# A change to a kernel

A Trainium2 kernel in raw Bass. Each change is traced through the code before it is run; then its result is given, and at the end why.

## The inputs

From the reference program:

~~~python
kernel_name = 'mk_seq_postln_d1_jaxref_r4_a7640d'
_drawn_inputs = setup_inputs
def setup_inputs(seed: int=0):
    np.random.seed(seed)
    _w = jnp.asarray
    def _L0_attn_setup():
        import jax, jax.numpy as jnp
        import numpy as np
        B, S, D, H = (2, 512, 512, 16)
        HD = D // H
        key = jax.random.key(seed)
        kx, kq, kk, kv, ko = jax.random.split(key, 5)
        scale = 1.0 / np.sqrt(D)
        return {'x': jax.random.normal(kx, (B, S, D), dtype=jnp.float32), 'wq': jax.random.normal(kq, (D, D), dtype=jnp.float32) * scale, 'wk': jax.random.normal(kk, (D, D), dtype=jnp.float32) * scale, 'wv': jax.random.normal(kv, (D, D), dtype=jnp.float32) * scale, 'wo': jax.random.normal(ko, (D, D), dtype=jnp.float32) * scale}
    _L0_attn_in = _L0_attn_setup()
    def _L0_ffn_setup():
        import jax, jax.numpy as jnp
        import numpy as np
        RANK = 64
        SCALING = 1.0 / RANK
        TEMPERATURE = 1.0
        key = jax.random.key(seed)
        k_x, k_a, k_b, k_w = jax.random.split(key, 4)
        B_, S, D = (4, 512, 512)
        E, R, O = (8, RANK, 512)
        x = jax.random.normal(k_x, (B_, S, D), dtype=jnp.float32)
        A = jax.random.normal(k_a, (E, R, D), dtype=jnp.float32) * (1.0 / np.sqrt(D))
        Bw = jax.random.normal(k_b, (E, O, R), dtype=jnp.float32) * 0.02
        Wr = jax.random.normal(k_w, (E, D), dtype=jnp.float32) * (1.0 / np.sqrt(D))
        br = jnp.zeros((E,), dtype=jnp.float32)
        return {'x': x, 'A': A, 'B': Bw, 'Wr': Wr, 'br': br}
    _L0_ffn_in = _L0_ffn_setup()
    _d = {'L0_attn_x': _L0_attn_in['x'], 'L0_attn_wq': _L0_attn_in['wq'], 'L0_attn_wk': _L0_attn_in['wk'], 'L0_attn_wv': _L0_attn_in['wv'], 'L0_attn_wo': _L0_attn_in['wo'], 'L0_ffn_A': _L0_ffn_in['A'], 'L0_ffn_B': _L0_ffn_in['B'], 'L0_ffn_Wr': _L0_ffn_in['Wr'], 'L0_ffn_br': _L0_ffn_in['br']}
    _x0 = _d['L0_attn_x']
    _d['L0_attn_x'] = jax.random.normal(jax.random.fold_in(jax.random.key(seed), 1), (4, 1024, 512), dtype=_x0.dtype)
    del _x0
    return _d
def setup_inputs(seed=0):
    import zlib
    import numpy as np
    out = dict(_drawn_inputs(seed))
    spreads = {'L0_ffn_br': (0.0, 0.8)}
    factors = {'L0_ffn_A': 8.0, 'L0_ffn_B': 8.0, 'L0_ffn_Wr': 8.0}
    for name, (base, spread) in spreads.items():
        noise = np.random.default_rng([zlib.crc32(name.encode()), seed]).standard_normal(out[name].shape)
        drawn = base * np.exp(spread * noise) if base else spread * noise
        out[name] = jnp.asarray(drawn.astype(out[name].dtype))
    for name, factor in factors.items():
        out[name] = (out[name] * factor).astype(out[name].dtype)
    return out
~~~

## The kernel

This version passes the check below. Parts that the changes do not touch are left out, as marked.

~~~python
from contextlib import ExitStack
import concourse.bass as bass
from concourse import mybir
def build_attention_lora_moe_block(nc, xT, x, wqT, wkT, wvT, woT, aT, bT, wrT, br, out):
    f32, f32r = mybir.dt.float32, mybir.dt.float32r
    ALU, ACT, AX = mybir.AluOpType, mybir.ActivationFunctionType, mybir.AxisListType
    D, TOK = xT.shape
    B, S, _ = x.shape
    E = br.shape[1]
    R = aT.shape[1] // E
    HD = 32
    H = D // HD
    KT = D // 128
    KB = S // 128
    PAIRS = H // 2
    QUADS = H // 4
    UNITS = 2 * KB
    HALVES = 2 * UNITS
    SLOTS = B * PAIRS
    LAST = SLOTS - 1
    MAXES = 4 * KB
    ADDS = UNITS - 2
    KS = 3 * HD + 2
    NP, NMX = 6, 3
    LEAD = 4
    MAX_AHEAD = MAXES + 2 * LEAD
    MAX_AT = 26
    EPS, SCALING = 1e-5, 1.0 / R
    K_HI, K_LO, Q_HI, Q_LO = range(4)
    QK_OF = ((0, 0), (0, 1), (1, 0), (1, 1))
    SLICES = 2 * QUADS
    CHUNKS = {"qk": KT, "v": KT, "o": KT, "part": KT - 1, "h": KT, "z": KT, "t1": 1, "t2": 1, "lg": 1, "den": 1}
    COST = {"qk": 13, "v": 13, "t1": 8, "t2": 8}
    def cost(kind):
        return COST.get(kind, 16)
    def qks(b, first, n):
        return [("qk", 16 * b + first + m) for m in range(n)]
    def tiles(kind, b, first, n):
        return [(kind, KB * b + first + m) for m in range(n)]
    def expert_pieces(b, fill):
        fill = list(fill)
        some = [len(fill) * (n + 1) // (KB + 2) - len(fill) * n // (KB + 2) for n in range(KB + 2)]
        def take(n):
            return [fill.pop(0) for _ in range(some[n])]
        at = KB * b
        pieces = [("t1", at)] + take(0) + [("lg", at), ("h", at), ("t1", at + 1)] + take(1) + [("t2", at)]
        for t in range(KB):
            if t + 1 < KB:
                pieces += [("lg", at + t + 1), ("h", at + t + 1)]
            pieces += ([("z", at + t)] if t + 1 < KB else [])
            if t + 2 < KB:
                pieces.append(("t1", at + t + 2))
            if t + 1 < KB:
                pieces.append(("t2", at + t + 1))
            pieces += take(t + 2)
        return pieces + fill + [("z", at + KB - 1)]
    def spread(pieces, rooms):
        size = [cost(kind) * CHUNKS[kind] for kind, _ in pieces]
        total, spent, out, n = sum(size), 0, [], 0
        for room in range(len(rooms)):
            out.append([])
            until = total * sum(rooms[:room + 1]) / sum(rooms)
            while n < len(pieces) and (room + 1 == len(rooms) or spent + size[n] / 2 <= until):
                out[-1].append(pieces[n])
                spent += size[n]
                n += 1
        return out
    PLAN, FROM, SPLIT_AT = {}, {}, {}
    for batch in range(B):
        at, final = PAIRS * batch, batch + 1 == B
        if batch == 0:
            PLAN[at], PLAN[at + 1], PLAN[at + 2] = qks(0, 7, 3), qks(0, 10, 3), qks(0, 13, 3)
            PLAN[at + 3], FROM[at + 3] = qks(1, 0, 1), 25
            for n in range(3):
                PLAN[at + 4 + n] = qks(1, 1 + 5 * n, 5)
            PLAN[at + 7] = tiles("v", 1, 0, 4)
        else:
            PLAN[at] = tiles("v", batch, 4, 4) + tiles("o", batch - 1, 0, 2)
            PLAN[at + 1] = tiles("o", batch - 1, 2, 6)
            fill = qks(batch + 1, 0, 13) if not final else []
            for n, pieces in enumerate(spread(expert_pieces(batch - 1, fill), [1] * 5)):
                PLAN[at + 2 + n] = pieces
            PLAN[at + 7] = tiles("part", 0, 0, 6) if final else qks(batch + 1, 13, 3) + tiles("v", batch + 1, 0, 4)
        if not final:
            SPLIT_AT[batch + 1] = at + (1 if batch else 3)
    OPENING = qks(0, 0, 4) + tiles("v", 0, 0, 8) + qks(0, 4, 1) + [("max_t", 0)] + qks(0, 5, 2)
    EARLY, left = {}, MAXES
    for kind, n in tiles("v", 0, 3, 5) + qks(0, 4, 1):
        for c in range(CHUNKS[kind]):
            EARLY[kind, n, c] = min(left, 1 + (c != 1))
            left -= EARLY[kind, n, c]
    AT, ENDS = {}, {}
    ORDER = [piece for piece in OPENING if piece[0] != "max_t"]
    for s in range(SLOTS):
        chunks = [(kind, n, c) for kind, n in PLAN[s] for c in range(CHUNKS[kind])]
        begin, spent, total = FROM.get(s, 0), 0, sum(cost(kind) for kind, _, _ in chunks)
        for kind, n, c in chunks:
            half = HALVES * s + begin + int((HALVES - begin) * (spent + cost(kind) / 2) / total)
            AT.setdefault(half, []).append((kind, n, c))
            if c + 1 == CHUNKS[kind]:
                ENDS.setdefault(half, []).append((kind, n))
            spent += cost(kind)
        ORDER += PLAN[s]
    ITEMS, made = {}, MAXES
    for half in range(HALVES * SLOTS):
        until = half + 1 + MAX_AHEAD if half >= HALVES else MAXES + (half + 1) * MAX_AHEAD // HALVES
        ITEMS[half] = range(made, min(until, MAXES * SLOTS))
        made = max(made, min(until, MAXES * SLOTS))
    def second(s):
        return s % 2 == 1 and (s < PAIRS - 1 or s > PAIRS * (B - 1))
    def den_at(s):
        return 10 if second(s) != second(s - 1) or s % PAIRS == 2 else 6
    TURN, turn = {}, 0
    for g in range(MAXES):
        TURN[g], turn = turn, turn + 1
    TURN["max_t", 0], turn = turn, turn + 1
    for half in range(HALVES * SLOTS):
        s, h = divmod(half, HALVES)
        for g in ITEMS[half]:
            TURN[g], turn = turn, turn + 1
        if h == MAX_AT and s < LAST:
            TURN["max_t", s + 1], turn = turn, turn + 1
        if s and h == den_at(s):
            TURN["den", s - 1], turn = turn, turn + 1
    TURNS = turn
    FIRST = KB * (B - 1)
    CLOSING = [("part", KB - 2), ("den", LAST), ("part", KB - 1)] + [("o", FIRST + t) for t in range(KB)]
    CLOSING += [("t1", FIRST), ("lg", FIRST), ("h", FIRST), ("t1", FIRST + 1), ("lg", FIRST + 1)]
    for t in range(KB):
        CLOSING.append(("t2", FIRST + t))
        if t + 1 < KB:
            CLOSING.append(("h", FIRST + t + 1))
        if t + 2 < KB:
            CLOSING.append(("t1", FIRST + t + 2))
        CLOSING.append(("z", FIRST + t))
        if t + 2 < KB:
            CLOSING.append(("lg", FIRST + t + 2))
    NORM, NORMS = {}, []
    for batch in range(B):
        for kind in ("o", "z"):
# ... lines 141 to 146 left out
    def ends(half, kind):
        return [n for k, n in ENDS.get(half, ()) if k == kind]
    ctx = ExitStack()
    with ctx:
        def sb(name, shape, dt=f32):
            return ctx.enter_context(nc.sbuf_tensor(name, shape, dt))
        def twins(name, shape):
            with nc.sbuf_tensor(name + "_f", shape, f32) as plain:
                pass
            return plain, sb(name, shape, f32r)
        def ps(name):
            return ctx.enter_context(nc.psum_tensor(name, [128, 512], f32))
        def sem(name):
            return ctx.enter_context(nc.semaphore(name))
        qk_d = nc.dram_tensor("qk_parts", (B, 4, D, S), f32).ap()
        wqk_d = nc.dram_tensor("wqk_parts", (SLICES, 128, 2, KT * 128), f32).ap()
        wv_d = nc.dram_tensor("wv_parts", (128, 2, KT, D), f32).ap()
        den_d = nc.dram_tensor("den_parts", (SLOTS, 4, 512), f32).ap()
# ... lines 165 to 168 left out
        xT_f, xT_s = twins("xT_s", [128, 2, KT, S])
# ... lines 170 to 173 left out
        pv_s, den_s, spread_s = sb("pv_s", [128, 2, 512]), sb("den_s", [128, 512]), sb("spread_s", [128, 16])
        r = sb("r", [128, KB, D])
        yT, hm, hmT = sb("yT", [128, D]), sb("hm", [128, E * R]), sb("hmT", [128, E * R])
        mxc, mm = sb("mxc", [128, 2, MAXES]), sb("mm", [128, 2, KB])
        mrow = sb("mrow", [2 * KB, 2, 128], f32r)
        ident, ones, rank = sb("ident", [128, 128]), sb("ones", [128, 32]), sb("rank", [128, E])
# ... lines 180 to 185 left out
        sc, mx, w = [ps(f"sc{i}") for i in range(2)], [ps(f"mx{i}") for i in range(NMX)], [ps(f"w{i}") for i in range(2)]
# ... lines 187 to 194 left out
        qk_ready, hi_done, lo_done, qk_stored = sem("qk_ready"), sem("hi_done"), sem("lo_done"), [sem(f"qk_stored{i}") for i in range(2)]
        v_ready, v_done = sem("v_ready"), sem("v_done")
        loaded0, loaded1 = [sem(f"loaded0_{i}") for i in range(3)], [sem(f"loaded1_{i}") for i in range(2)]
        m_loaded = sem("m_loaded")
        mx_ready, mx_done, comb_done = sem("mx_ready"), sem("mx_done"), sem("comb_done")
        mt_ready, mhi_done = sem("mt_ready"), sem("mhi_done")
# ... lines 201 to 210 left out
        out_done, out_stored = sem("out_done"), sem("out_stored")
        FREED_BY = {"qk": lo_done, "v": v_done, "o": o_added, "part": part_added, "h": hm_done, "z": z_added, "t1": yT_done,
                    "t2": hmT_done, "lg": lg_copied}
        BANK, BEFORE = {}, {}
        for n, piece in enumerate(ORDER):
            BANK[piece], BEFORE[piece] = w[n % 2], ORDER[n - 2] if n > 1 else None
        ring = [w[len(ORDER) % 2], mx[0], mx[1], mx[2], sc[0], sc[1], w[1 - len(ORDER) % 2]]
        for n, piece in enumerate(CLOSING):
            late = CLOSING[n - 7] if n > 6 else ORDER[-2] if n == 0 else ORDER[-1] if n == 6 else None
            BANK["last", piece], BEFORE["last", piece] = ring[n % 7], late
        def stack(q, i):
            return (stack0[:, q % 3, :, :], stack1[:, q % 2, :, :])[i]
        def tokens(tensor, b, t, n):
            return tensor.rearrange("b s d -> (b s) d")[S * b + 128 * t:S * b + 128 * (t + n), :] \
                .rearrange("(t p) d -> p t d", p=128)
        x_tail = xT_f[:, 0, :, :].rearrange("p k (a d) -> p (k a) d", d=D)
        att_flat = attT[:, :, :].rearrange("p k t -> p (k t)")
        def sums(s):
            if not second(s):
                return Psum[:, :, :]
            if s < PAIRS:
                return r[:, 0:4, :].rearrange("p (i a) d -> p i (a d)", i=2)
            return xT_f[:, 1, 0:2, :]
        def raw_slice(j):
            g, kind = j // 2, j % 2
            return r[:, KT * kind:KT * kind + KT, 128 * g:128 * g + 128]
        def slice_parts(j):
            if j < 2:
                return [wqk_s[:, j, n, :, :] for n in range(2)]
            return [att_flat[:, 512 * j:512 * j + 512].bitcast(f32r).rearrange("p (k n) -> p k n", n=128), raw_slice(j).bitcast(f32r)]
        def res(b):
            return x_tail if b + 1 == B else r[:, :, :]
        def den_half(s):
            return HALVES * (s + 1) + den_at(s + 1)
        def norm_half(s):
            return HALVES * (s + 2) + 4 if s % PAIRS == 0 else den_half(s) + 8
        def adds_until(v):
            p, k = divmod(v, UNITS)
            return ADDS * p + (k if k < 2 else k - 2) + 1
        CONSTS = 4 + 3 + E
        block = ctx.enter_context(nc.Block())
        @block.sync
        def _(sp):
            xT_v = xT.rearrange("(k p) t -> p k t", p=128)
            def load_x(b, c):
                sp.dma_start(xT_f[:, 1, :, 512 * c:512 * c + 512],
                             xT_v[:, :, S * b + 512 * c:S * b + 512 * c + 512]).then_inc(x_loaded[c], 16)
            def load_res(b):
                if b + 1 == B:
                    sp.wait_ge(qk_ready, 16 * B)
                    sp.wait_ge(v_ready, KB * B)
                elif b:
                    sp.wait_ge(out_stored, 64 * b)
                else:
                    sp.wait_ge(den_done, PAIRS - 2)
                sp.dma_start(res(b), tokens(x, b, 0, KB)).then_inc(r_loaded, 16)
            def load_raw(part):
                for kind, source in enumerate((wqT, wkT)):
                    sp.dma_start(r[:, KT * kind:KT * kind + KT, part], source.rearrange("(k p) n -> p k n", p=128)[:, :, part]) \
                        .then_inc(rest_raw, 16)
            def store_slice(j):
                sp.wait_ge(slice_lo, j + 1)
                for n, half in enumerate(slice_parts(j)):
                    sp.dma_start(wqk_d[j, :, n, :].rearrange("p (k n) -> p k n", n=128), half.bitcast(f32)).then_inc(slices_stored, 16)
            def load_weights(j):
                sp.wait_ge(qk_ready, 2 * (j - 1))
                if j < SLICES:
                    sp.wait_ge(slices_stored, 32 * SLICES)
                sp.dma_start(wqk_s[:, j % 2, :, :, :].bitcast(f32).rearrange("p a k n -> p (a k n)"),
                             wqk_d[j % SLICES].rearrange("p a n -> p (a n)")).then_inc(wqk_loaded[j % 2], 16)
            def load_ab(b):
                sp.wait_ge(v_ready, KB * (b + 1))
                if b == 1:
                    sp.wait_ge(wv_stored, 16)
                for s, d in ((a_s, aT), (b_s, bT)):
                    sp.dma_start(s, d.rearrange("(k p) n -> p k n", p=128)).then_inc(ab_loaded, 16)
            def load_wv(b):
                sp.wait_ge(z_ready, KB * (b - 1))
                sp.dma_start(wide[:, :, :, :].bitcast(f32), wv_d).then_inc(wv_loaded, 16)
            def store_qk(n):
                b, g, (kind, c) = n // 16, n % 16 // 4, QK_OF[n % 4]
                hi = (Q_HI, K_HI)[kind]
                sp.wait_ge(lo_done, n + 1)
                sp.dma_start(qk_d[b, hi:hi + 2, 128 * g:128 * g + 128, 512 * c:512 * c + 512].rearrange("l d t -> d l t"),
                             split[:, n % 2, :, :].bitcast(f32)).then_inc(qk_stored[n % 2], 16)
            def load_stack(q, i):
                b, h = q // PAIRS, 2 * (q % PAIRS) + i
                for stored in qk_stored:
                    sp.wait_ge(stored, 16 * (2 * (q // 2) + 2))
                free = q - (3, 2)[i]
                if free >= 0:
                    sp.wait_ge(sc_ready, HALVES * (free + 1))
                for n, (k_part, q_part) in enumerate(((K_HI, Q_HI), (K_LO, Q_HI), (K_HI, Q_LO))):
                    sp.dma_start(stack(q, i)[HD * n:HD * n + HD, :, :].bitcast(f32),
                                 qk_d[b, k_part:q_part + 1:q_part - k_part, HD * h:HD * h + HD, :].rearrange("s d t -> d s t")) \
                        .then_inc((loaded0[q % 3], loaded1[q % 2])[i], 16)
            def load_max(q):
                sp.wait_ge(mx_done, TURN["max_t", q] + 1)
                for i in range(2):
                    for a in range(2):
                        sp.dma_start(stack(q, i)[3 * HD + a:3 * HD + a + 1, 1, :].bitcast(f32).rearrange("a (r t) -> a r t", t=128),
                                     mrow[KB * i:KB * i + KB, a, :].bitcast(f32)).then_inc(m_loaded, 16)
            def spread_den(s):
                sp.wait_ge(mx_done, TURN["den", s] + 1)
                if s:
                    sp.wait_ge(rec_done, s)
                for j in range(4):
                    sp.dma_start(spread_s[HD * j:HD * j + HD, :], den_s[HD * j:HD * j + 1, :].rearrange("a (r t) -> a r t", t=16)) \
                        .then_inc(den_spread, 16)
            def store_rec(s):
                sp.wait_ge(rec_done, s + 1)
                sp.dma_start(den_d[s].rearrange("j (r t) -> (j r) t", t=16), spread_s[:, :]).then_inc(rec_stored, 16)
            def load_rden(s):
                sp.wait_ge(rec_stored, 16 * (s + 1))
                for j in range(4):
                    sp.dma_start(den_s[HD * j:HD * j + HD, :], den_d[s, j:j + 1, :].to_broadcast([HD, 512])).then_inc(rden_loaded, 16)
            def store(b, t, n=2):
                sp.wait_ge(out_done, KB * b + t + n)
                sp.dma_start(tokens(out, b, t, n), res(b)[:, t:t + n, :]).then_inc(out_stored, 16)
# ... lines 330 to 384 left out
        def _(pool):
            pool.memset(ident[:, :], 0.0).then_inc(ident_zero, 1)
            pool.wait_ge(ident_zero, 1)
            pool.affine_select(out=ident[:, :], in_=ident[:, :], compare_op=ALU.not_equal, fill=1.0,
# ... lines 389 to 394 left out
            pool.dma_start(b_s, wvT.rearrange("(k p) n -> p k n", p=128)).then_inc(wv_raw, 16)
            pool.wait_ge(qk_ready, 5)
            for s, d in ((wo_s, woT), (wr_s, wrT)):
                pool.dma_start(s[:, :, :], d.rearrange("(k p) n -> p k n", p=128)).then_inc(tail_loaded, 16)
            pool.dma_start(br_s[:, :], br.to_broadcast([128, E])).then_inc(tail_loaded, 16)
            def add(s, k):
                unit, i = UNITS * s + k, k % 2
                pool.wait_ge(exp_done, 2 * unit + 2)
                if k < 4:
                    if k == 2:
# ... lines 405 to 409 left out
                        if s == PAIRS * (B - 1) + 1:
                            pool.wait_ge(qk_ready, 16 * B)
                            pool.wait_ge(v_ready, KB * B)
                    pool.tensor_tensor(sums(s)[:, i, :], P[:, (unit - 2) % NP, :], P[:, unit % NP, :], ALU.add).then_inc(add_done, 1)
                else:
                    pool.wait_ge(add_done, ADDS * s + k - 3)
                    pool.tensor_tensor(sums(s)[:, i, :], sums(s)[:, i, :], P[:, unit % NP, :], ALU.add).then_inc(add_done, 1)
            def deviation(group):
                first, n = NORMS[group]
                g = slice(first, first + n)
                pool.wait_ge(mv_done, group + 1)
                if group:
                    pool.wait_ge(nmr_done, group)
                pool.tensor_tensor(ve[:, 0:n], mv[:, g, 1], eps_s[:, 0:n], ALU.add).then_inc(dev_step, 1)
                pool.tensor_tensor(nmean[:, 0:n], mv[:, g, 0], mone[:, 0:n], ALU.mult).then_inc(dev_step, 1)
                pool.wait_ge(dev_step, 3 * group + 2)
                pool.tensor_tensor(rstd[:, g], ve[:, 0:n], mhalf[:, 0:n], ALU.pow).then_inc(dev_step, 1)
                pool.wait_ge(dev_step, 3 * group + 3)
                pool.tensor_tensor(nmr[:, g], nmean[:, 0:n], rstd[:, g], ALU.mult).then_inc(nmr_done, 1)
# ... lines 429 to 445 left out
            for half in range(HALVES * SLOTS):
# ... lines 447 to 455 left out
                if h % 2 and h >= 4:
                    add(s, h // 2)
                    added += 1
            for group in range(NORM["o", FIRST], len(NORMS)):
                deviation(group)
        @block.tensor
        def _(pe):
            def begin(piece, last):
                late = BEFORE["last", piece] if last else BEFORE[piece]
                if late and late[0] == "den":
                    pe.wait_ge(rec_done, LAST + 4)
                elif late:
                    pe.wait_ge(FREED_BY[late[0]], late[1] + 1)
                return BANK["last", piece] if last else BANK[piece]
            def three(bank, weights, moving, kt):
                for n, (i, j) in enumerate(((0, 0), (0, 1), (1, 0))):
                    done = pe.matmul(bank[:, :], weights[i], moving[j], start=(kt == 0 and n == 0), stop=(kt == KT - 1 and n == 2))
                return done
            def qk(n, kt, bank):
                (kind, c), j, b = QK_OF[n % 4], n // 2, n // 16
                if b == 0 or kt == 0:
                    pe.wait_ge(x_lo, 2 * KT * b + KT * c + (KT if b else kt + 1))
                if kt == 0 and n % 2 == 0:
                    if j < 2:
# ... lines 480 to 484 left out
                if kt == KT - 1:
                    done.then_inc(qk_ready, 1)
            def v(n, kt, bank):
                b, kb = divmod(n, KB)
                if kt == 0:
                    pe.wait_ge(x_lo, 2 * KT * b + KT * (kb // 4 + 1))
                    if b > 1:
                        pe.wait_ge(wv_loaded, 16 * (b - 1))
                if n == 0:
                    pe.wait_ge(wv_lo, kt + 1)
                done = three(bank, [xT_s[:, i, kt, 128 * kb:128 * kb + 128] for i in range(2)], [wide[:, i, kt, :] for i in range(2)], kt)
                if kt == KT - 1:
                    done.then_inc(v_ready, 1)
            def o(n, kt, bank, only=False):
                t = n % KB
                if kt == 0 and n == 0:
                    pe.wait_ge(tail_loaded, 48)
                if t == 0:
                    pe.wait_ge(norm_done, 2 * PAIRS * (n // KB + 1))
                done = pe.matmul(bank[:, :], attT[:, kt, 128 * t:128 * t + 128], wo_s[:, kt, :],
                                 start=(kt == 0 or only), stop=(kt == KT - 1))
                if kt == KT - 1:
                    done.then_inc(o_ready, 1)
            def part(t, kt, bank):
                if t == 0 and kt == 0:
                    pe.wait_ge(norm_done, 2 * (SLOTS - 2))
                done = pe.matmul(bank[:, :], attT[:, kt, 128 * t:128 * t + 128], wo_s[:, kt, :],
                                 start=(kt == 0), stop=(kt == KT - 2))
                if kt == KT - 2:
                    done.then_inc(part_ready, 1)
            def t1(n, _, bank):
                pe.wait_ge(y_done, n + 1)
                for kt in range(KT):
                    done = pe.transpose(bank[:, 128 * kt:128 * kt + 128], res(n // KB)[:, n % KB, 128 * kt:128 * kt + 128], ident[:, :])
                done.then_inc(t1_ready, 1)
            def lg(n, _, bank):
                pe.wait_ge(yT_done, n + 1)
                for kt in range(KT):
                    done = pe.matmul(bank[:, 0:E], yT[:, 128 * kt:128 * kt + 128], wr_s[:, kt, :], start=(kt == 0), stop=(kt == KT - 1))
                done.then_inc(lg_ready, 1)
            def h(n, kt, bank):
                if kt == 0:
                    pe.wait_ge(yT_done, n + 1)
                    pe.wait_ge(ab_loaded, 32 * min(n // KB + 1, B - 1))
                done = pe.matmul(bank[:, :], yT[:, 128 * kt:128 * kt + 128], a_s[:, kt, :], start=(kt == 0), stop=(kt == KT - 1))
                if kt == KT - 1:
                    done.then_inc(h_ready, 1)
            def t2(n, _, bank):
                pe.wait_ge(hm_done, n + 1)
                for kt in range(KT):
                    done = pe.transpose(bank[:, 128 * kt:128 * kt + 128], hm[:, 128 * kt:128 * kt + 128], ident[:, :])
                done.then_inc(t2_ready, 1)
            def z(n, kt, bank):
                if kt == 0:
                    pe.wait_ge(hmT_done, n + 1)
                done = pe.matmul(bank[:, :], hmT[:, 128 * kt:128 * kt + 128], b_s[:, kt, :], start=(kt == 0), stop=(kt == KT - 1))
                if kt == KT - 1:
                    done.then_inc(z_ready, 1)
            def den(s, _, bank=None):
                if bank is None:
                    bank = mx[TURN["den", s] % NMX]
                    pe.wait_ge(mx_done, TURN["den", s] - NMX + 1)
                pe.wait_ge(add_done, ADDS * (s + 1))
                for c in range(2):
                    for i in range(2):
                        at = HD * (2 * c + i)
                        done = pe.matmul(bank[at:at + HD, :], ones[:, :], sums(s)[:, i, 512 * c:512 * c + 512],
                                         start=True, stop=True)
                done.then_inc(den_done, 1)
            def max_t(q):
                pe.wait_ge(comb_done, q + 1)
                turn = TURN["max_t", q]
                pe.wait_ge(mx_done, turn - NMX + 1)
                pe.transpose(mx[turn % NMX][0:2 * KB, 0:128], mm[:, :, :].rearrange("p i a -> p (i a)"), ident[:, :]).then_inc(mt_ready, 1)
            KIND = {"qk": qk, "v": v, "o": o, "part": part, "t1": t1, "lg": lg, "h": h, "t2": t2, "z": z, "den": den}
            def max_item(g):
                q, m = divmod(g, MAXES)
                i, qb, c = m // (2 * KB), m // 2 % KB, m % 2
                if m % (2 * KB) == 0:
                    pe.wait_ge((loaded0[q % 3], loaded1[q % 2])[i], 48 * (q // (3, 2)[i] + 1))
                if TURN[g] >= NMX:
                    pe.wait_ge(mx_done, TURN[g] - NMX + 1)
                pe.matmul(mx[TURN[g] % NMX][:, :], stack(q, i)[0:3 * HD, 1, 128 * qb:128 * qb + 128],
                          stack(q, i)[0:3 * HD, 0, 512 * c:512 * c + 512], start=True, stop=True).then_inc(mx_ready, 1)
            def score(unit, c):
                s, k = divmod(unit, UNITS)
                kb, i = k // 2, k % 2
                if k == 0 and c == 0:
                    pe.wait_ge(m_loaded, 64 * (s + 1))
                if unit:
                    pe.wait_ge(exp_done, 2 * unit + c - 1)
                pe.matmul(sc[c][:, :], stack(s, i)[0:KS, 0, 128 * kb:128 * kb + 128],
                          stack(s, i)[0:KS, 1, 512 * c:512 * c + 512], start=True, stop=True).then_inc(sc_ready, 1)
            def out_block(s, kb):
                pe.wait_ge(exp_done, 2 * (UNITS * s + 2 * kb + 2))
                if s % PAIRS == 0:
                    pe.wait_ge(v_done, KB * (s // PAIRS) + kb + 1)
                if kb == 0 and s:
                    pe.wait_ge(pv_copied, s)
                for c in range(2):
                    for i in range(2):
                        at, head = HD * (2 * c + i), 2 * (s % PAIRS) + i
                        done = pe.matmul(pv[at:at + HD, :], V[:, kb, HD * head:HD * head + HD],
                                         P[:, (UNITS * s + 2 * kb + i) % NP, 512 * c:512 * c + 512],
                                         start=(kb == 0), stop=(kb == KB - 1))
                done.then_inc(pv_done, 1)
            pe.wait_ge(const_ready, CONSTS)
            early = iter(range(MAXES))
            for piece in OPENING:
# ... lines 594 to 598 left out
                for c in range(CHUNKS[kind]):
                    KIND[kind](n, c, bank)
                    for _ in range(EARLY.get((kind, n, c), 0)):
                        max_item(next(early))
            for half in range(HALVES * SLOTS):
                unit, c = divmod(half, 2)
                s, k = divmod(unit, UNITS)
                score(unit, c)
                for g in ITEMS[half]:
                    max_item(g)
                if half % HALVES == MAX_AT and s < LAST:
                    max_t(s + 1)
                if s and half % HALVES == den_at(s):
                    den(s - 1, 0)
                if c == 1 and k == 1 and s:
                    out_block(s - 1, KB - 1)
                if c == 1 and k % 2 == 1 and k >= 3:
                    out_block(s, (k - 3) // 2)
                for kind, n, chunk in AT.get(half, ()):
                    bank = begin((kind, n), False) if chunk == 0 else BANK[kind, n]
                    KIND[kind](n, chunk, bank)
            out_block(LAST, KB - 1)
            pe.wait_ge(exp_done, 2 * UNITS * SLOTS)
            pe.wait_ge(mx_done, TURNS)
            for piece in CLOSING:
                kind, n = piece
                bank = begin(piece, True)
                if kind == "o":
                    o(n, KT - 1, bank, True)
                else:
                    for c in range(CHUNKS[kind]):
                        KIND[kind](n, c, bank)
        @block.scalar
        def _(act):
            for kind, source in enumerate((wqT, wkT)):
                act.dma_start(r[:, KT * kind:KT * kind + KT, 0:128], source.rearrange("(k p) n -> p k n", p=128)[:, :, 0:128]) \
                    .then_inc(first_raw, 16)
            def x_high(b, m):
                c, kt = divmod(m, KT)
                act.wait_ge(x_loaded[c], 16 * (b + 1))
                act.activation(xT_s[:, 0, kt, 512 * c:512 * c + 512], xT_f[:, 1, kt, 512 * c:512 * c + 512],
                               ACT.Copy).then_inc(x_hi, 1)
            def slice_high(j):
                if j < 2:
                    act.wait_ge(first_raw, 32)
                else:
                    act.wait_ge(rest_raw, 32)
                act.activation(slice_parts(j)[0], raw_slice(j), ACT.Copy).then_inc(slice_hi, 1)
            def wv_high(kt):
                act.wait_ge(wv_raw, 16)
                act.activation(wide[:, 0, kt, :], wide_f[:, 1, kt, :], ACT.Copy).then_inc(wv_hi, 1)
            def exp(unit, c):
                if c == 0 and unit >= NP:
                    act.wait_ge(pv_done, (unit - NP) // 2 + 1)
                    act.wait_ge(add_done, adds_until(unit - NP))
                act.wait_ge(sc_ready, 2 * unit + c + 1)
                act.activation(P[:, unit % NP, 512 * c:512 * c + 512], sc[c][:, :], ACT.Exp).then_inc(exp_done, 1)
            def hi_part(n):
                act.wait_ge(qk_ready, n + 1)
                if n > 1:
                    act.wait_ge(qk_stored[n % 2], 16 * (n // 2))
                act.activation(split[:, n % 2, 0, :], BANK["qk", n][:, :], ACT.Copy).then_inc(hi_done, 1)
            def copy_v(n):
                act.wait_ge(v_ready, n + 1)
                if n >= KB:
                    act.wait_ge(pv_done, KB * (PAIRS * (n // KB) - 1) + n % KB + 1)
                act.activation(V[:, n % KB, :], BANK["v", n][:, :], ACT.Copy).then_inc(v_done, 1)
            def copy_out(s):
                act.wait_ge(pv_done, KB * (s + 1))
                if s > 1:
                    act.wait_ge(norm_done, 2 * (s - 1))
                act.activation(pv_s[:, s % 2, :], pv[:, :], ACT.Copy).then_inc(pv_copied, 1)
            def copy_max(q):
                act.wait_ge(mt_ready, q + 1)
                if q:
                    act.wait_ge(m_loaded, 64 * q)
                act.activation(mrow[:, 0, :], mx[TURN["max_t", q] % NMX][0:2 * KB, 0:128], ACT.Copy).then_inc(mhi_done, 1)
            def copy_yT(n, bank):
                act.wait_ge(t1_ready, n + 1)
                if n:
                    act.wait_ge(h_ready, n)
                act.activation(yT[:, :], bank[:, :], ACT.Copy).then_inc(yT_done, 1)
            def copy_hmT(n, bank):
                act.wait_ge(t2_ready, n + 1)
                if n:
                    act.wait_ge(z_ready, n)
                act.activation(hmT[:, :], bank[:, :], ACT.Copy).then_inc(hmT_done, 1)
            def softmax_sum(n):
                act.wait_ge(nlmax_done, n + 1)
                act.activation(lexp[:, :], lsb[:, :], ACT.Exp, bias=nlmax[:, :], accum_out=lsum[:, :]).then_inc(lexp_done, 1)
            def layer_norm(kind, n):
                b, t = divmod(n, KB)
                act.wait_ge(nmr_done, NORM[kind, n] + 1)
                act.activation(res(b)[:, t, :], res(b)[:, t, :], ACT.Identity, bias=nmr[:, t:t + 1],
                               scale=rstd[:, t:t + 1]).then_inc(out_done if kind == "z" else y_done, 1)
            slice_high(0)
            for m in range(2 * KT):
# ... lines 696 to 738 left out
            for kind, n in CLOSING:
# ... lines 740 to 747 left out
                elif kind == "t2":
                    copy_hmT(n, BANK["last", (kind, n)])
                    if t in (3, 5, 7):
                        for m in range(2):
                            layer_norm("z", FIRST + t - 3 + m)
            for m in range(2):
                layer_norm("z", FIRST + KB - 2 + m)
        @block.vector
        def _(dve):
            def max_item(g):
                q, m = divmod(g, MAXES)
                dve.wait_ge(mx_ready, g + 1)
                dve.tensor_reduce(mxc[:, q % 2, m:m + 1], mx[TURN[g] % NMX][:, :], AX.X, ALU.max).then_inc(mx_done, 1)
                if m == MAXES - 1:
                    dve.wait_ge(mx_done, TURN[g] + 1)
                    if q:
                        dve.wait_ge(mt_ready, q)
                    dve.tensor_reduce(mm[:, :, :], mxc[:, q % 2, :].rearrange("p (i a c) -> p i a c", i=2, c=2), AX.X,
                                      ALU.max, negate=True).then_inc(comb_done, 1)
            def max_lo(q):
                dve.wait_ge(mhi_done, q + 1)
                dve.tensor_tensor(mrow[:, 1, :], mx[TURN["max_t", q] % NMX][0:2 * KB, 0:128], mrow[:, 0, :].bitcast(f32),
                                  ALU.subtract).then_inc(mx_done, 1)
            def x_low(b, m):
                c, kt = divmod(m, KT)
                at = slice(512 * c, 512 * c + 512)
                dve.wait_ge(x_hi, 2 * KT * b + m + 1)
                dve.tensor_tensor(xT_s[:, 1, kt, at], xT_f[:, 1, kt, at], xT_s[:, 0, kt, at].bitcast(f32), ALU.subtract).then_inc(x_lo, 1)
            def slice_low(j):
                high, low = slice_parts(j)
                dve.wait_ge(slice_hi, j + 1)
                dve.tensor_tensor(low, raw_slice(j), high.bitcast(f32), ALU.subtract).then_inc(slice_lo, 1)
            def wv_low(kt):
                dve.wait_ge(wv_hi, kt + 1)
                dve.tensor_tensor(wide[:, 1, kt, :], wide_f[:, 1, kt, :], wide[:, 0, kt, :].bitcast(f32), ALU.subtract).then_inc(wv_lo, 1)
            def copy_den(s):
                dve.wait_ge(den_done, s + 1)
                if s:
                    dve.wait_ge(norm_done, 2 * s)
                dve.tensor_copy(den_s[:, :], mx[TURN["den", s] % NMX][:, :]).then_inc(mx_done, 1)
            def lo_part(n):
                dve.wait_ge(hi_done, n + 1)
                dve.tensor_tensor(split[:, n % 2, 1, :], BANK["qk", n][:, :], split[:, n % 2, 0, :].bitcast(f32),
                                  ALU.subtract).then_inc(lo_done, 1)
            def reciprocal(s):
                dve.wait_ge(den_spread, 64 * (s + 1))
                if s:
                    dve.wait_ge(rec_stored, 16 * s)
                dve.reciprocal(spread_s[:, :], spread_s[:, :]).then_inc(rec_done, 1)
            def last_normalise(c, bank):
                p = PAIRS - 1
                if c == 0:
                    dve.wait_ge(den_done, SLOTS)
                    dve.wait_ge(norm_done, 2 * LAST)
                    for n in range(4):
                        dve.reciprocal(den_s[:, 128 * n:128 * n + 128], bank[:, 128 * n:128 * n + 128]).then_inc(rec_done, 1)
                    dve.wait_ge(rec_done, LAST + 4)
                    dve.wait_ge(pv_copied, SLOTS)
                dve.tensor_tensor(attT[64 * (p % 2):64 * (p % 2) + 64, p // 2, 512 * c:512 * c + 512],
                                  pv_s[64 * c:64 * c + 64, LAST % 2, :], den_s[64 * c:64 * c + 64, :], ALU.mult).then_inc(norm_done, 1)
            def statistics(kind, n):
                b, t = divmod(n, KB)
                at = 2 * KB * b + KB * (kind == "z") + t + 1
                dve.bn_stats(stats[:, t, :], res(b)[:, t, :]).then_inc(stats_done, 1)
                first, size = NORMS[NORM[kind, n]]
                if t == first + size - 1:
                    dve.wait_ge(stats_done, at)
                    dve.memset(settle[:, :], 0.0)
                    if size == 2:
                        dve.bn_aggr(mv[:, t - 1, :], stats[:, t - 1, :])
                    dve.bn_aggr(mv[:, t, :], stats[:, t, :]).then_inc(mv_done, 1)
            def add_part(t, bank):
                dve.wait_ge(r_loaded, 16 * B)
                dve.wait_ge(part_ready, t + 1)
                dve.tensor_tensor(res(B - 1)[:, t, :], bank[:, :], res(B - 1)[:, t, :], ALU.add).then_inc(part_added, 1)
            def add_attention(n, bank):
                b, t = divmod(n, KB)
                dve.wait_ge(r_loaded, 16 * (b + 1))
                dve.wait_ge(o_ready, n + 1)
                dve.tensor_tensor(res(b)[:, t, :], bank[:, :], res(b)[:, t, :], ALU.add).then_inc(o_added, 1)
                dve.wait_ge(o_added, n + 1)
                statistics("o", n)
            def add_experts(n, bank):
                b, t = divmod(n, KB)
                dve.wait_ge(z_ready, n + 1)
                dve.tensor_tensor(res(b)[:, t, :], bank[:, :], res(b)[:, t, :], ALU.add).then_inc(z_added, 1)
                dve.wait_ge(z_added, n + 1)
                statistics("z", n)
            def largest_logit(n, bank):
                at = 5 * n
                dve.wait_ge(lg_ready, n + 1)
                if n == 0:
                    dve.wait_ge(tail_loaded, 48)
                dve.tensor_tensor(lsb[:, :], bank[:, 0:E], br_s[:, :], ALU.add).then_inc(lg_copied, 1)
                dve.wait_ge(lg_copied, n + 1)
                dve.tensor_reduce(nlmax[:, :], lsb[:, :], AX.X, ALU.max, negate=True).then_inc(nlmax_done, 1)
                dve.tensor_reduce(lmax[:, :], lsb[:, :], AX.X, ALU.max).then_inc(gate_step, 1)
            def gates(n):
                at = 5 * n
                dve.wait_ge(lexp_done, n + 1)
                dve.wait_ge(gate_step, at + 1)
                dve.reciprocal(lrec[:, :], lsum[:, :]).then_inc(gate_step, 1)
                dve.scalar_tensor_tensor(out=eq[:, :], in0=lsb[:, :], scalar=lmax[:, :], in1=rank[:, :],
                                         op0=ALU.is_ge, op1=ALU.mult).then_inc(gate_step, 1)
                dve.wait_ge(gate_step, at + 3)
                dve.tensor_reduce(eqm[:, :], eq[:, :], AX.X, ALU.max).then_inc(gate_step, 1)
                dve.wait_ge(gate_step, at + 4)
                dve.tensor_scalar(gate[:, :], eq[:, :], eqm[:, :], lrec[:, :], ALU.is_equal,
                                  ALU.mult).then_inc(gate_step, 1)
            def masked(n, bank):
                dve.wait_ge(h_ready, n + 1)
                if n:
                    dve.wait_ge(t2_ready, n)
                dve.wait_ge(gate_step, 5 * n + 5)
                dve.scalar_tensor_tensor(out=hm[:, :].rearrange("p (e r) -> p e r", e=E),
                                         in0=bank[:, :].rearrange("p (e r) -> p e r", e=E), scalar=SCALING,
                                         in1=gate[:, :].unsqueeze(2).to_broadcast([128, E, R]),
                                         op0=ALU.mult, op1=ALU.mult).then_inc(hm_done, 1)
            dve.memset(stack0[3 * HD:KS, :, 0, :].bitcast(f32), 1.0).then_inc(const_ready, 1)
            dve.memset(stack1[3 * HD:KS, :, 0, :].bitcast(f32), 1.0).then_inc(const_ready, 1)
            dve.memset(ones[:, :], 1.0).then_inc(const_ready, 1)
            for e in range(E):
# ... lines 870 to 937 left out
def kernel(L0_attn_x, L0_attn_wq, L0_attn_wk, L0_attn_wv, L0_attn_wo, L0_ffn_A, L0_ffn_B, L0_ffn_Wr, L0_ffn_br):
# ... lines 939 to 957 left out
    args = [nc.dram_tensor(n, a.shape, mybir.dt.from_np(a.dtype), kind="ExternalInput").ap() for n, a in arrays.items()]
    out = nc.dram_tensor("out", x.shape, mybir.dt.float32, kind="ExternalOutput").ap()
# ... lines 960 to 963 left out
~~~

## The check

Each version is built for the chip and then run in the instruction-level simulator with its race detector on. The run must end, and the outputs must be finite and agree with the reference within bounds. A version can fail by a data race, a semaphore race, a deadlock, NaN or inf, wrong values, a read of memory that it has not written, or a refusal by the build. The simulator fills memory that was never written with NaN and refuses most reads of bytes that still belong to an earlier tile. The race detector takes semaphore waits and drains, with what follows from them, as order. Queue order serves between TensorE's matmuls and transposes, except in the row-tile case below; on another engine it does not order a compute instruction's write after an earlier compute instruction's read, whatever the distance. It also counts as data races, when nothing orders them, two engines on one PSUM bank and 32-partition quadrant, reads included; two matmuls from different row tiles of one tiling mode into one bank and quadrant; and two Pool instructions in which different Q7 cores both read or both write the same 16 partitions, the cores being counted from each operand's start partition. A wait on an engine's compute instruction covers its earlier compute instructions. Most reads of SBUF or PSUM bytes last written under another tensor's name are refused, padding included.

## Change 1, to the kernel above

~~~diff
--- before.py
+++ after.py
@@ -29,6 +29,7 @@
     K_HI, K_LO, Q_HI, Q_LO = range(4)
     QK_OF = ((0, 0), (0, 1), (1, 0), (1, 1))
     SLICES = 2 * QUADS
+    SHORT = ("t1", "t2", "lg")
     CHUNKS = {"qk": KT, "v": KT, "o": KT, "part": KT - 1, "h": KT, "z": KT, "t1": 1, "t2": 1, "lg": 1, "den": 1}
     COST = {"qk": 13, "v": 13, "t1": 8, "t2": 8}
     def cost(kind):
@@ -43,16 +44,11 @@
         def take(n):
             return [fill.pop(0) for _ in range(some[n])]
         at = KB * b
-        pieces = [("t1", at)] + take(0) + [("lg", at), ("h", at), ("t1", at + 1)] + take(1) + [("t2", at)]
+        pieces = [("t1", at)] + take(0) + [("lg", at), ("h", at), ("t1", at + 1)] + take(1)
         for t in range(KB):
-            if t + 1 < KB:
-                pieces += [("lg", at + t + 1), ("h", at + t + 1)]
-            pieces += ([("z", at + t)] if t + 1 < KB else [])
-            if t + 2 < KB:
-                pieces.append(("t1", at + t + 2))
-            if t + 1 < KB:
-                pieces.append(("t2", at + t + 1))
-            pieces += take(t + 2)
+            pieces += ([("z", at + t - 1)] if t else []) + [("t2", at + t)]
+            pieces += ([("lg", at + t + 1)] if t + 1 < KB else []) + take(t + 2)
+            pieces += ([("h", at + t + 1)] if t + 1 < KB else []) + ([("t1", at + t + 2)] if t + 2 < KB else [])
         return pieces + fill + [("z", at + KB - 1)]
     def spread(pieces, rooms):
         size = [cost(kind) * CHUNKS[kind] for kind, _ in pieces]
@@ -100,7 +96,7 @@
             if c + 1 == CHUNKS[kind]:
                 ENDS.setdefault(half, []).append((kind, n))
             spent += cost(kind)
-        ORDER += PLAN[s]
+        ORDER += [piece for piece in PLAN[s] if piece[0] not in SHORT]
     ITEMS, made = {}, MAXES
     for half in range(HALVES * SLOTS):
         until = half + 1 + MAX_AHEAD if half >= HALVES else MAXES + (half + 1) * MAX_AHEAD // HALVES
@@ -110,19 +106,29 @@
         return s % 2 == 1 and (s < PAIRS - 1 or s > PAIRS * (B - 1))
     def den_at(s):
         return 10 if second(s) != second(s - 1) or s % PAIRS == 2 else 6
-    TURN, turn = {}, 0
+    TURNS, TURN, FREES, frees = [], {}, {}, 0
+    def next_turn(what):
+        TURN[what], FREES[what] = len(TURNS), frees + (what[0] not in SHORT)
+        TURNS.append(what)
+        return FREES[what]
     for g in range(MAXES):
-        TURN[g], turn = turn, turn + 1
-    TURN["max_t", 0], turn = turn, turn + 1
+        frees = next_turn(("max", g))
+    frees = next_turn(("max_t", 0))
     for half in range(HALVES * SLOTS):
         s, h = divmod(half, HALVES)
         for g in ITEMS[half]:
-            TURN[g], turn = turn, turn + 1
+            frees = next_turn(("max", g))
         if h == MAX_AT and s < LAST:
-            TURN["max_t", s + 1], turn = turn, turn + 1
+            frees = next_turn(("max_t", s + 1))
         if s and h == den_at(s):
-            TURN["den", s - 1], turn = turn, turn + 1
-    TURNS = turn
+            frees = next_turn(("den", s - 1))
+        for kind, n, _ in AT.get(half, ()):
+            if kind in SHORT:
+                frees = next_turn((kind, n))
+    def blocks(s, k):
+        if s == PAIRS - 1:
+            return ((k - 3) // 2,) if k % 2 and k >= 3 else ()
+        return ((k - 5) // 2, (k - 3) // 2) if k % 4 == 1 and k >= 5 else ()
     FIRST = KB * (B - 1)
     CLOSING = [("part", KB - 2), ("den", LAST), ("part", KB - 1)] + [("o", FIRST + t) for t in range(KB)]
     CLOSING += [("t1", FIRST), ("lg", FIRST), ("h", FIRST), ("t1", FIRST + 1), ("lg", FIRST + 1)]
@@ -214,6 +220,8 @@
         BANK, BEFORE = {}, {}
         for n, piece in enumerate(ORDER):
             BANK[piece], BEFORE[piece] = w[n % 2], ORDER[n - 2] if n > 1 else None
+        for turn, piece in enumerate(TURNS):
+            BANK[piece] = mx[turn % NMX]
         ring = [w[len(ORDER) % 2], mx[0], mx[1], mx[2], sc[0], sc[1], w[1 - len(ORDER) % 2]]
         for n, piece in enumerate(CLOSING):
             late = CLOSING[n - 7] if n > 6 else ORDER[-2] if n == 0 else ORDER[-1] if n == 6 else None
@@ -253,6 +261,9 @@
         def _(sp):
             xT_v = xT.rearrange("(k p) t -> p k t", p=128)
             def load_x(b, c):
+                if b and c == 0:
+                    sp.wait_ge(qk_ready, 16 * b)
+                    sp.wait_ge(v_ready, KB * b)
                 sp.dma_start(xT_f[:, 1, :, 512 * c:512 * c + 512],
                              xT_v[:, :, S * b + 512 * c:S * b + 512 * c + 512]).then_inc(x_loaded[c], 16)
             def load_res(b):
@@ -305,13 +316,13 @@
                                  qk_d[b, k_part:q_part + 1:q_part - k_part, HD * h:HD * h + HD, :].rearrange("s d t -> d s t")) \
                         .then_inc((loaded0[q % 3], loaded1[q % 2])[i], 16)
             def load_max(q):
-                sp.wait_ge(mx_done, TURN["max_t", q] + 1)
+                sp.wait_ge(mx_done, FREES["max_t", q])
                 for i in range(2):
                     for a in range(2):
                         sp.dma_start(stack(q, i)[3 * HD + a:3 * HD + a + 1, 1, :].bitcast(f32).rearrange("a (r t) -> a r t", t=128),
                                      mrow[KB * i:KB * i + KB, a, :].bitcast(f32)).then_inc(m_loaded, 16)
             def spread_den(s):
-                sp.wait_ge(mx_done, TURN["den", s] + 1)
+                sp.wait_ge(mx_done, FREES["den", s])
                 if s:
                     sp.wait_ge(rec_done, s)
                 for j in range(4):
@@ -460,7 +471,18 @@
                 deviation(group)
         @block.tensor
         def _(pe):
+            def take_turn(what):
+                turn = TURN[what]
+                if turn >= NMX:
+                    old, n = TURNS[turn - NMX]
+                    if old in SHORT:
+                        pe.wait_ge(FREED_BY[old], n + 1)
+                    else:
+                        pe.wait_ge(mx_done, FREES[old, n])
+                return BANK[what]
             def begin(piece, last):
+                if not last and piece[0] in SHORT:
+                    return take_turn(piece)
                 late = BEFORE["last", piece] if last else BEFORE[piece]
                 if late and late[0] == "den":
                     pe.wait_ge(rec_done, LAST + 4)
@@ -542,8 +564,7 @@
                     done.then_inc(z_ready, 1)
             def den(s, _, bank=None):
                 if bank is None:
-                    bank = mx[TURN["den", s] % NMX]
-                    pe.wait_ge(mx_done, TURN["den", s] - NMX + 1)
+                    bank = take_turn(("den", s))
                 pe.wait_ge(add_done, ADDS * (s + 1))
                 for c in range(2):
                     for i in range(2):
@@ -553,18 +574,16 @@
                 done.then_inc(den_done, 1)
             def max_t(q):
                 pe.wait_ge(comb_done, q + 1)
-                turn = TURN["max_t", q]
-                pe.wait_ge(mx_done, turn - NMX + 1)
-                pe.transpose(mx[turn % NMX][0:2 * KB, 0:128], mm[:, :, :].rearrange("p i a -> p (i a)"), ident[:, :]).then_inc(mt_ready, 1)
+                bank = take_turn(("max_t", q))
+                pe.transpose(bank[0:2 * KB, 0:128], mm[:, :, :].rearrange("p i a -> p (i a)"), ident[:, :]).then_inc(mt_ready, 1)
             KIND = {"qk": qk, "v": v, "o": o, "part": part, "t1": t1, "lg": lg, "h": h, "t2": t2, "z": z, "den": den}
             def max_item(g):
                 q, m = divmod(g, MAXES)
                 i, qb, c = m // (2 * KB), m // 2 % KB, m % 2
                 if m % (2 * KB) == 0:
                     pe.wait_ge((loaded0[q % 3], loaded1[q % 2])[i], 48 * (q // (3, 2)[i] + 1))
-                if TURN[g] >= NMX:
-                    pe.wait_ge(mx_done, TURN[g] - NMX + 1)
-                pe.matmul(mx[TURN[g] % NMX][:, :], stack(q, i)[0:3 * HD, 1, 128 * qb:128 * qb + 128],
+                bank = take_turn(("max", g))
+                pe.matmul(bank[:, :], stack(q, i)[0:3 * HD, 1, 128 * qb:128 * qb + 128],
                           stack(q, i)[0:3 * HD, 0, 512 * c:512 * c + 512], start=True, stop=True).then_inc(mx_ready, 1)
             def score(unit, c):
                 s, k = divmod(unit, UNITS)
@@ -610,16 +629,20 @@
                     max_t(s + 1)
                 if s and half % HALVES == den_at(s):
                     den(s - 1, 0)
-                if c == 1 and k == 1 and s:
-                    out_block(s - 1, KB - 1)
-                if c == 1 and k % 2 == 1 and k >= 3:
-                    out_block(s, (k - 3) // 2)
+                if c == 1 and s:
+                    for kb in blocks(s - 1, UNITS + k):
+                        if kb < KB:
+                            out_block(s - 1, kb)
+                if c == 1:
+                    for kb in blocks(s, k):
+                        out_block(s, kb)
                 for kind, n, chunk in AT.get(half, ()):
                     bank = begin((kind, n), False) if chunk == 0 else BANK[kind, n]
                     KIND[kind](n, chunk, bank)
-            out_block(LAST, KB - 1)
+            for kb in blocks(LAST, UNITS + 1):
+                out_block(LAST, kb)
             pe.wait_ge(exp_done, 2 * UNITS * SLOTS)
-            pe.wait_ge(mx_done, TURNS)
+            pe.wait_ge(mx_done, max(FREES.values()))
             for piece in CLOSING:
                 kind, n = piece
                 bank = begin(piece, True)
@@ -672,7 +695,7 @@
                 act.wait_ge(mt_ready, q + 1)
                 if q:
                     act.wait_ge(m_loaded, 64 * q)
-                act.activation(mrow[:, 0, :], mx[TURN["max_t", q] % NMX][0:2 * KB, 0:128], ACT.Copy).then_inc(mhi_done, 1)
+                act.activation(mrow[:, 0, :], BANK["max_t", q][0:2 * KB, 0:128], ACT.Copy).then_inc(mhi_done, 1)
             def copy_yT(n, bank):
                 act.wait_ge(t1_ready, n + 1)
                 if n:
@@ -757,16 +780,16 @@
             def max_item(g):
                 q, m = divmod(g, MAXES)
                 dve.wait_ge(mx_ready, g + 1)
-                dve.tensor_reduce(mxc[:, q % 2, m:m + 1], mx[TURN[g] % NMX][:, :], AX.X, ALU.max).then_inc(mx_done, 1)
+                dve.tensor_reduce(mxc[:, q % 2, m:m + 1], BANK["max", g][:, :], AX.X, ALU.max).then_inc(mx_done, 1)
                 if m == MAXES - 1:
-                    dve.wait_ge(mx_done, TURN[g] + 1)
+                    dve.wait_ge(mx_done, FREES["max", g])
                     if q:
                         dve.wait_ge(mt_ready, q)
                     dve.tensor_reduce(mm[:, :, :], mxc[:, q % 2, :].rearrange("p (i a c) -> p i a c", i=2, c=2), AX.X,
                                       ALU.max, negate=True).then_inc(comb_done, 1)
             def max_lo(q):
                 dve.wait_ge(mhi_done, q + 1)
-                dve.tensor_tensor(mrow[:, 1, :], mx[TURN["max_t", q] % NMX][0:2 * KB, 0:128], mrow[:, 0, :].bitcast(f32),
+                dve.tensor_tensor(mrow[:, 1, :], BANK["max_t", q][0:2 * KB, 0:128], mrow[:, 0, :].bitcast(f32),
                                   ALU.subtract).then_inc(mx_done, 1)
             def x_low(b, m):
                 c, kt = divmod(m, KT)
@@ -784,7 +807,7 @@
                 dve.wait_ge(den_done, s + 1)
                 if s:
                     dve.wait_ge(norm_done, 2 * s)
-                dve.tensor_copy(den_s[:, :], mx[TURN["den", s] % NMX][:, :]).then_inc(mx_done, 1)
+                dve.tensor_copy(den_s[:, :], BANK["den", s][:, :]).then_inc(mx_done, 1)
             def lo_part(n):
                 dve.wait_ge(hi_done, n + 1)
                 dve.tensor_tensor(split[:, n % 2, 1, :], BANK["qk", n][:, :], split[:, n % 2, 0, :].bitcast(f32),
~~~

### Trace

1. The hunks, in order.
   - `SHORT` names t1, t2 and lg.
   - `expert_pieces` reorders the pieces.
   - `ORDER` drops the short pieces, so w banks alternate only over the long ones.
   - `TURN`/`TURNS`/`FREES` are rebuilt, and short pieces take turns in the three mx banks.
   - `blocks(s, k)` sets when `out_block` runs.
   - `BANK` gains entries for all turns.
   - `load_x` gains waits on `qk_ready` and `v_ready`.
   - `load_max` and `spread_den` wait on `FREES`.
   - `take_turn` serves `begin`, `den`, `max_t` and `max_item`.
   - The main PE loop and its tail use `blocks`, and the closing wait becomes `max(FREES.values())`.
   - ACT and DVE readers look banks up in `BANK`.

2. Counting of `mx_done`. `FREES[what] = frees + (what[0] not in SHORT)`, and the returned value is stored back in `frees`. With max items 0..31 the values are 1..32, and ("max_t", 0) gets 33, as `TURN + 1` gave before. A later t1 takes a turn but leaves `frees` alone, and its reader `copy_yT` increments `yT_done`, not `mx_done`. `max_item`, `max_lo` and `copy_den` each increment `mx_done` once, so counts agree with increments. The DVE order of these calls is partly left out; their relative turn order is unaltered.

3. Turn order against PE order. The builder walks ITEMS, max_t at h == 26, den, then short pieces in `AT`. The PE loop issues `max_item`, `max_t`, `den`, `out_block`, then `AT` pieces. `out_block` uses pv, so the orders match. Opening: 32 early items, with ("max_t", 0) after qk 4 and no short piece, matching turns 0..32.

4. Reuse of an mx bank. At turn T, `take_turn` inspects `TURNS[T - 3]`. If it is ("lg", 5), PE waits `lg_copied >= 6`, incremented by the DVE add reading `bank[:, 0:E]`, the only reader. For t1 it is `yT_done`, for t2 `hmT_done`, each from an ACT copy. For ("max_t", q) it is the `max_lo` count, and `max_lo` waits `mhi_done`, so the ACT reader is covered as well. No two engines share a bank unordered.

5. Names. Could a BANK key be overwritten? Short pieces have left `ORDER`; "max", "max_t" and "den" were never in it; the last batch uses ("last", piece). `BANK["den", s]` exists for s up to 30, and `den(LAST)` receives its bank. `BEFORE[piece]` is not read for short pieces since `begin` returns first. The keys are disjoint.

6. Dependencies in the new piece order. Opening: t1(0), lg(0), h(0), t1(1). Then t=0: t2(0), lg(1), h(1), t1(2). t=1: z(0), t2(1), lg(2), h(2), t1(3). t=7: z(6), t2(7), then z(7).
   - `copy_yT(2)` waits `h_ready >= 2`: h(1) precedes t1(2), and lg(1) precedes h(1), so both yT readers are covered.
   - `masked(1)` waits `t2_ready >= 1`: t2(0) precedes h(1).
   - `copy_hmT(1)` waits `z_ready >= 1`: z(0) precedes t2(1).
   - `largest_logit(1)` rewrites `lsb`: lg(1) follows t2(0), which waited for `hm_done >= 1` and thus the gates.

   These dependencies contain no cycle.

7. Can the shorter ring deadlock with the ACT or DVE queue? After the first slot there is one max item per half. A dense batch costs 1280 + 676 = 1956 over 160 halves, about 12 per half. With t2 at half h and lg at h+1, the turns are t2 = T, item T+1, lg T+2, item T+3 at h+2. That item waits for the t2 copy, and score(h+2) is already issued. ACT can finish exps through h+2 before the copy. An lg at T is needed only some two or three halves later. The queue loops are left out, so their lag is not shown; the older order already required the yT and hmT copies within about two or three halves.

8. `blocks`, with UNITS = 16. An ordinary slot gives k=5: (0,1), k=9: (2,3), k=13: (4,5), and k=17 in the next slot's k=1: (6,7). At 21 it gives (8,9), removed by `kb < KB`. Slot 7 gives block 0 at k=3 through 6 at k=15, then 7 at 17. The tail `blocks(LAST, 17)` gives (6,7). Every block occurs once, in order, so `start` at 0 and `stop` at 7 hold.

9. P ring, NP = 6. exp(6) and exp(7) need block 0, exp(8) and exp(9) block 1; both are issued after score(5,1). exp(10) needs block 2, issued after score(9,1), and block 3 waits for exp unit 7. exp(18) needs block 6, issued after score(17,1). Before each issue point, the required exps need only earlier blocks. The delay does not close a cycle.

10. V reuse. `copy_v(8)` needs slot 7's block 0; v(8) ends near half 7, and slot 7 keeps block 0 at half 7. In slot 15 qk work costs 156 and v work 4*4*8 = 128, so v(16) ends near half 21 and v(19) near 31. Blocks 0..3 are issued by half 19. In slot 16, v(22) ends near half 12 and needs slot 15's block 6, issued at half 3. Slot 16's blocks 4,5 come at half 27, after v(20), v(21). `pv_copied` for block 0 now has longer to arrive.

11. `load_x` waits. `xT_f` aliases `xT_s`, whose part 1 is read by qk and v. For b=1 the waits are `qk_ready >= 16` and `v_ready >= 8`; for b=2, 32 and 16, reached within slots 6 and 8. Could SP block before a needed `store_qk`? SP's sequence is left out. The earlier version already had to order this overwrite after those same reads to be race-free, so the wait adds an explicit form of an existing requirement. No printed line makes it circular.

12. Closing reuse of mx banks. Items end at half 983, in slot 30; the last short, t2(23), comes at half 982. PE waits `max(FREES.values())`, which excludes shorts. Does anything cover them? h/lg waited `yT_done` for t1(23); z(23) waited `hmT_done >= 24`; t2(23) waited `hm_done >= 24`, after `lg_copied` through the gates. All these waits precede CLOSING on PE, so den, part and o in mx[0..2] write after the readers.

13. The riskiest new access is a max matmul overwriting a bank that held a short piece; `pe.wait_ge(FREED_BY[old], n + 1)` closes it. Residual doubt is a queue-lag deadlock in the left-out ACT, DVE and SP loops. Printed lines show no fault, so the forecast is a pass.

Verdict before the run: it passes the check (chance of passing: 82 in 100).

### Result

The version passed the check. It also gave the right result on a Trainium2 chip.

## Why change 1 passed

A near version failed with a data race:

~~~text
RaceCondition: Single-core race (core 0)
WRITE(xT_s_f) without proper synchronization with prior op READ(xT_s) which is PE instruction #1369, but this WRITE is only synchronized with PE instructions through #1361. The current op is SDMA packets on HWDGE queue of SP (qSPDynamicHW) engines 0,1,2,3,4,5,6,7,8,9,10,11,12,13,14,15 (#234 on engine 0).
Prior Instruction I-5327 :  PE Matmult out=[dt.float32@w1_set:[[512, 128], [1, 512]]] in=[dt.float32r@wide_set+1536:[[4096, 128], [1, 512]], dt.float32r@xT_s_set+7552:[[8192, 128], [1, 128]]] start_tensor_calc=False stop_tensor_calc=True tile_size=(128, 128) tile_position=(0, 0)  update:S[v_ready]++1
[cut]
~~~

From that version to this one (the hunks that bear on the fault; 16 others are left out):

~~~diff
--- before.py
+++ after.py
@@ -83,5 +79,5 @@
             PLAN[at + 7] = tiles("part", 0, 0, 6) if final else qks(batch + 1, 13, 3) + tiles("v", batch + 1, 0, 4)
         if not final:
-            SPLIT_AT[batch + 1] = at + (0 if batch else 3)
+            SPLIT_AT[batch + 1] = at + (1 if batch else 3)
     OPENING = qks(0, 0, 4) + tiles("v", 0, 0, 8) + qks(0, 4, 1) + [("max_t", 0)] + qks(0, 5, 2)
     EARLY, left = {}, MAXES
@@ -254,4 +262,7 @@
             xT_v = xT.rearrange("(k p) t -> p k t", p=128)
             def load_x(b, c):
+                if b and c == 0:
+                    sp.wait_ge(qk_ready, 16 * b)
+                    sp.wait_ge(v_ready, KB * b)
                 sp.dma_start(xT_f[:, 1, :, 512 * c:512 * c + 512],
                              xT_v[:, :, S * b + 512 * c:S * b + 512 * c + 512]).then_inc(x_loaded[c], 16)
~~~

The most exposed place is the reload of x. `twins` lays `xT_f` over `xT_s`, so `load_x` overwrites halves that qk and v matmuls read. In the near version `load_x` had no waits of its own and the split came a slot earlier: `SPLIT_AT[batch + 1] = at + (0 if batch else 3)`.

Its message shows the result: an SP DMA write of `xT_s_f` was ordered only through PE #1361, while #1369 still read `xT_s`. The offsets identify the reader. 7552 = 4096 + 3072 + 384, so it reads part 1, kt 3, kb 3. With `update:S[v_ready]++1` it is the last matmul of a v tile; likely v(11), at the end of slot 7, with `load_x(2, 0)` as the writer.

The passing version has `at + (1 if batch else 3)` and, in `load_x`, `sp.wait_ge(qk_ready, 16 * b)` and `sp.wait_ge(v_ready, KB * b)`. For b = 2 these are 32 and 16, so all four v tiles of slot 8 are covered too. The wait stands only at c == 0, but SP issues the c = 1 load behind it. The kernel before change 1 had no such wait; there the later split, with waits partly left out, presumably kept the order. Either line alone on the new schedule is not run. The rule, that only waits and drains, with what follows from them, order a DMA after a PE read, comes from the check.

The trace in hindsight. The forecast was right. Step 11 decided it: it saw that the overwritten half is read by qk and v, and gave the waits 32 and 16. It argued partly from the earlier version having been race-free, and treated the wait as one more form of an existing requirement; the near run shows that this order could be lost when the split moves. Step 13 named the max banks as the riskiest place instead; step 4 closes those. One step has false numbers: step 10 costs v at 8, but `COST` gives v 13. The v work of slot 15 is 4*4*13 = 208, so v(16) ends near half 17, not 21, and v(22) ends near half 14 of slot 16, not 12. Its conclusion stands, since block 0 of slot 15 is issued at half 11 and block 6 at half 3 of slot 16. Steps 7 and 11 left queue lag and a blocked SP open because the ACT, DVE and SP loops are left out; the pass settles that neither deadlocks in the simulator, and the chip run also gave the right result.

To carry over. When a reload into an aliased buffer moves relative to its readers, check that a wait of the issuing engine, at the DMA or before it, covers the last matmul that reads the old bytes, here through `qk_ready` and `v_ready`, and do not rely on its place in the schedule alone.
